# A change to a kernel

A Trainium2 kernel in raw Bass. Each change is traced through the code before it is run; then its result is given, and at the end why.

## The inputs

From the reference program:

~~~python
kernel_name = 'mk_gps_d2_gnn_r8_f8d8bc'
~~~

The reference program's inputs, by name, type and shape:

~~~text
x: float32 [6250, 256]
src: int32 [100000]
dst: int32 [100000]
edge_type_4: int32 [100000]
edge_type_8: int32 [100000]
L0_gnn_weights: float32 [4, 4, 256, 256]
L0_gnn_roots: float32 [4, 256, 256]
L0_gnn_biases: float32 [4, 256]
L0_gnn_ln_gamma: float32 [4, 256]
L0_gnn_ln_beta: float32 [4, 256]
L0_mix_Wqkv: float32 [768, 256]
L0_mix_ln1_g: float32 [256]
L0_mix_ln1_b: float32 [256]
L0_mix_W1: float32 [256, 256]
L0_mix_b1: float32 [256]
L0_mix_W2: float32 [256, 256]
L0_mix_b2: float32 [256]
L0_mix_ln2_g: float32 [256]
L0_mix_ln2_b: float32 [256]
L0_ffn_attention_mask: float32 [8, 1, 1, 512]
L0_ffn_wr: float32 [256, 1]
L0_ffn_br: float32 [1]
L0_ffn_w1: float32 [256, 1024]
L0_ffn_b1: float32 [1024]
L0_ffn_w2: float32 [1024, 256]
L0_ffn_b2: float32 [256]
L1_gnn_weight: float32 [8, 256, 256]
L1_gnn_gamma: float32 [256]
L1_gnn_beta: float32 [256]
L1_mix_wq: float32 [256, 256]
L1_mix_wk: float32 [256, 256]
L1_mix_wv: float32 [256, 256]
L1_mix_wo: float32 [256, 256]
L1_mix_bo: float32 [256]
L1_mix_ln_k_g: float32 [64]
L1_mix_ln_k_b: float32 [64]
L1_mix_ln_v_g: float32 [64]
L1_mix_ln_v_b: float32 [64]
L1_ffn_Wr: float32 [256, 8]
L1_ffn_br: float32 [8]
L1_ffn_W1: float32 [8, 256, 512]
L1_ffn_b1: float32 [8, 512]
L1_ffn_W2: float32 [8, 512, 256]
L1_ffn_b2: float32 [8, 256]
L1_ffn_gamma: float32 [256]
L1_ffn_beta: float32 [256]
~~~

## The kernel

This version passes the check below. Parts that the changes do not touch are left out, as marked.

~~~python
from contextlib import ExitStack
import concourse.bass as bass
from concourse import mybir
ALU = mybir.AluOpType
ACT = mybir.ActivationFunctionType
AX = mybir.AxisListType
F32 = mybir.dt.float32
BF16 = mybir.dt.bfloat16
I32 = mybir.dt.int32
ds = bass.ds
P = 128
N = 6250
D = 256
KH = D // P
E = 100000
NT = -(-N // P)
GT = 7
NG = NT // GT
NP = NT * P
LAST = N - (NT - 1) * P
GR = GT * P
# ... lines 22 to 32 stand in the diff
EP = 125
EC = E // EP
# ... lines 35 to 41 stand in the diff
    def plan(self, banks, rounds):
        base = list(self.used)
# ... lines 44 to 55 left out
def group(resident, g):
    return resident[:, ds(g * (GT * D), GT * D)].rearrange("p (k c) -> p k c", c=D)
def tile_of(resident, g, k, a=0, w=D):
# ... lines 59 to 65 stand in the diff
    eng.reg_load([reg], c.order[0:1, ds(j, 1)])
    return eng.snap(reg, min_val=0, max_val=NT - 1)
def gate(eng, c):
    eng.sem_inc(c.gates[str(eng.engine)], 1)
def transposed(pe, c, src, turn, j0, g, ready=None):
    for h in range(KH):
        for n, (k0, m) in enumerate(CH):
# ... lines 73 to 75 left out
            for k in range(k0, k0 + m):
                last = c.nc.tensor.transpose(c.bank[b][:, (k - k0) * P:(k - k0 + 1) * P], src(k, h), c.ident[:])
            last.then_inc(c.bank_full[b], 1)
def evacuate_transposed(act, c, dst, turn, j0, g, done):
    for h in range(KH):
        for n, (k0, m) in enumerate(CH):
            b, t = turn(j0 + 2 * h + n, g)
            act.wait_ge(c.bank_full[b], t)
            c.nc.scalar.copy(dst[:, h, k0 * P:(k0 + m) * P], c.bank[b][:, 0:m * P]).then_inc(c.bank_free[b], 1)
    act.wait_ge(c.bank_free[b], t + 1)
    act.sem_inc(done, 1)
def stats(dve, c, src, g, s_bn, s_mv):
    for k in range(GT):
        c.nc.vector.bn_stats(c.bn[:, k, :], src(k)).then_inc(s_bn, 1)
# ... lines 90 to 128 left out
        ins = c.nc.vector.tensor_scalar(dst(k), src(k), c.mv[:, k, 0:1], c.rs[:, k:k + 1], ALU.subtract, ALU.mult)
# ... lines 130 to 132 left out
def carver(resident, size=NT * D):
    at = [0]
# ... lines 135 to 146 left out
class Phase:
    def __init__(self, nc, name):
        self.nc, self.name, self.held, self.stack = nc, name, [], ExitStack()
    def sem(self, name):
        self.held.append(self.nc.alloc_semaphore(f"{self.name}_{name}"))
        return self.held[-1]
    def sems(self, names):
        return [self.sem(n) for n in names.split()]
    def sb(self, name, shape, dtype=F32):
        return self.stack.enter_context(self.nc.sbuf_tensor(f"{self.name}_{name}", shape, dtype))
# ... lines 157 to 162 left out
def edge_tables(nc, c, src, dst, et4, et8):
    with Phase(nc, "edges") as ph:
        sb, sem = ph.sb, ph.sem
# ... lines 166 to 170 left out
        cnt = sb("cnt", [P, NT], F32)
        cnt_i = sb("cnt_i", [P, NT], I32)
        nst = sb("nst", [P, NT], F32)
# ... lines 174 to 184 left out
        e0 = sb("e0", [P, SB], F32)
        e0_i = sb("e0_i", [P, SB], I32)
# ... lines 187 to 193 stand in the diff
        valid = c.agg[:, SB * 4 * P:SB * 5 * P].rearrange("p (b s) -> p b s", b=SB)
        row8 = sb("row8", [P, SB * P], I32)
        cut_xn, cut_agg = carver(c.xn[:, SB * 4 * P:], NT * D - SB * 4 * P), carver(c.agg[:, SB * 5 * P:], NT * D - SB * 5 * P)
        of_rel = [cut_xn(EC)[0:EP] for _ in range(REL0)]
        ahead, behind = [cut_agg(EC)[0:EP] for _ in range(REL0)], [cut_agg(EC)[0:EP] for _ in range(REL0)]
        in_first, in_last, own, part, hit = (cut_xn(EC)[0:EP] for _ in range(5))
# ... lines 200 to 202 left out
        upper, lower = sb("upper", [EP, EP], F32), sb("lower", [EP, EP], F32)
        meets = sb("meets", [EP, 4, EP], F32)
        run_counts = sb("run_counts", [EP, 2, REL0], F32)
# ... lines 206 to 213 stand in the diff
        s_ends, s_turned, s_meet, s_extra = (sem(n) for n in ("ends_spread", "ends_turned", "meetings_made", "extras_made"))
        turn = c.ledger.plan([b for b in range(7)] + [7], 1)
        with nc.Block() as block:
            @block.sync
            def _(sp):
                for to, of in ((e_src, src), (e_dst, dst), (e_t4, et4), (e_t8, et8)):
                    sp.dma_start(to[:], of.rearrange("(p n) -> p n", p=EP)).then_inc(s_in, 16)
                sp.wait_ge(s_rec, 4 + 1)
                sp.dma_start(rec_d[0:E, :].rearrange("(p n) f -> p n f", p=EP), e_rec[:]).then_inc(s_recd, 16)
                sp.dma_start(rec_d[E:RECN, :], e_tail[:]).then_inc(s_recd, 16)
                sp.wait_ge(s_ti, 1)
# ... lines 225 to 234 stand in the diff
                nc.gpsimd.iota(step_no[:], [[P, SB]], base=0, channel_multiplier=1,
                               allow_small_or_imprecise_dtypes=True).then_inc(s_iota, 1)
                nc.gpsimd.iota(slot_no[:], [[1, P]], base=0, channel_multiplier=0,
                               allow_small_or_imprecise_dtypes=True).then_inc(s_iota, 1)
                pool.wait_ge(s_recd, 32)
                pool.wait_ge(s_e0, 1)
                for b in range(SB):
                    nc.gpsimd.indirect_dma_start(
                        out=rows[:, b, :], out_offset=None, in_=rec_d,
                        in_offset=bass.IndirectOffsetOnAxis(ap=e0_i[:, b:b + 1], axis=0)).then_inc(s_gat, 16)
            @block.vector
            def _(dve):
                v = nc.vector
                done = [0]
                def then(ins):
                    done[0] += 1
                    ins.then_inc(s_v, 1)
                    dve.wait_ge(s_v, done[0])
# ... lines 253 to 257 left out
                v.tensor_copy(ends_row[:], ends[:].unsqueeze(2).to_broadcast([EP, 2, EP])).then_inc(s_ends, 1)
# ... lines 259 to 271 left out
                v.scalar_tensor_tensor(meets[:, 0, :], first_row, ends[:, 1:2], upper[:], ALU.is_equal, ALU.mult).then_inc(s_meet, 1)
                v.scalar_tensor_tensor(meets[:, 1, :], first_row, ends[:, 0:1], lower[:], ALU.is_equal, ALU.mult).then_inc(s_meet, 1)
                v.scalar_tensor_tensor(meets[:, 2, :], last_row, ends[:, 1:2], upper[:], ALU.is_equal, ALU.mult).then_inc(s_meet, 1)
                v.scalar_tensor_tensor(meets[:, 3, :], last_row, ends[:, 0:1], lower[:], ALU.is_equal, ALU.mult).then_inc(s_meet, 1)
# ... lines 276 to 289 left out
                v.reciprocal(e_rec[:, :, 3].bitcast(F32), own).then_inc(s_rec, 1)
                v.scalar_tensor_tensor(e_rec[:, :, 0], e_t4[:], float(NP), e_src[:], ALU.mult, ALU.add).then_inc(s_rec, 1)
                v.scalar_tensor_tensor(e_rec[:, :, 1], e_t8[:], float(NP), e_src[:], ALU.mult, ALU.add).then_inc(s_rec, 1)
                v.tensor_copy(e_rec[:, :, 2], e_dst[:]).then_inc(s_rec, 1)
                for t in range(1, NT + 1):
                    if t > 1:
                        dve.wait_ge(s_below, t)
                    v.tensor_scalar(hit[:], e_dst[:], float(P * t), 0.0, ALU.is_lt, ALU.add,
                                    accum_out=below[:, t:t + 1]).then_inc(s_below, 1)
# ... lines 299 to 307 stand in the diff
                then(v.scalar_tensor_tensor(key[:], cnt[:], 64.0, no, ALU.mult, ALU.add))
                then(v.tensor_tensor(pairs, over_inner(key[:]), over_outer(key[:]), ALU.is_le))
# ... lines 310 to 313 left out
                then(v.tensor_scalar(over_all[:], rank[:], float(NT), float(1 << 20), ALU.is_equal, ALU.mult))
                then(v.tensor_tensor(incl[:], incl[:], over_all[:], ALU.add))
                then(v.tensor_tensor(pairs, over_inner(rank[:]), over_outer(c.iota[:, 1:NT + 1]), ALU.is_equal))
# ... lines 317 to 323 stand in the diff
                wide = lambda a: a.unsqueeze(1).to_broadcast([P, SB, NT])
                num = step_no[:].unsqueeze(2).to_broadcast([P, SB, NT])
# ... lines 326 to 334 left out
                then(v.tensor_scalar(e0[:], e0[:], float(E), None, ALU.min))
                v.tensor_copy(e0_i[:], e0[:]).then_inc(s_e0, 1)
                then(v.tensor_tensor(left[:], end_f[:], e0[:], ALU.subtract))
# ... lines 338 to 346 stand in the diff
                    for f in (0, 1):
# ... lines 348 to 354 left out
                for b in range(SB):
                    bb, t = turn(1 + b if b < 6 else 7, 0)
                    dve.wait_ge(c.bank_full[bb], t)
                    for f, to in enumerate((c.row4, row8, c.local, c.weight)):
                        ins = v.tensor_copy(to[:, b * P:(b + 1) * P], c.bank[bb][:, f * P:(f + 1) * P])
# ... lines 360 to 365 stand in the diff
                pe.wait_ge(s_ends, 1)
                for n in range(2):
                    ins = nc.tensor.transpose(c.bank[6][0:EP, n * P:n * P + EP], ends_row[:, n, :], c.ident[0:EP, 0:EP])
                ins.then_inc(s_turned, 1)
                pe.wait_ge(s_meet, 4)
                for n in range(2):
                    to = c.bank[7][0:EP, n * REL0:(n + 1) * REL0]
# ... lines 373 to 384 left out
class EdgeSum:
# ... lines 386 to 461 stand in the diff
        for hook in hooks:
            hook(s)
    return after
# ... lines 465 to 469 left out
class Post:
    def __init__(self, nc, c, ph, cut, scratch, vecs, w):
# ... lines 472 to 474 left out
        (self.s_bn, self.s_mv, self.s_root, self.s_u1, self.s_u2, self.s_neg, self.s_exp, self.s_elu, self.s_new, self.s_kept,
         self.s_turned, self.s_xt, self.s_prod, self.s_out, self.s_base) = (ph.sem(f"post_{n}") for n in (
            "partial", "variance", "root_steps", "scaled", "normal", "negative_part", "exp", "elu", "state_made", "state_kept",
            "turned", "xt", "products", "evicted", "base_made"))
        self.s_store = [ph.sem(f"post_stored{j}") for j in range(2)]
    def vector(self, dve, n, t, cols, last=False):
        v, c = self.nc.vector, self.c
# ... lines 482 to 488 stand in the diff
                gate(dve, c)
# ... lines 490 to 512 left out
            if s == 14 and not last:
                dve.wait_ge(self.s_prod, n * 3 - 2)
                v.tensor_tensor(agg, c.bank[1][:, 0:D], self.vecs[:, 2, :], ALU.add).then_inc(self.s_base, 1)
        return after
    def exponential(self, act, n):
        act.wait_ge(self.s_u2, n)
        gate(act, self.c)
        self.nc.scalar.activation(self.ex, self.u, ACT.Relu, scale=-1.0).then_inc(self.s_neg, 1)
        act.wait_ge(self.s_neg, n)
        gate(act, self.c)
        self.nc.scalar.activation(self.ex, self.ex, ACT.Exp, scale=-1.0).then_inc(self.s_exp, 1)
    def tensor(self, pe, n):
        c, t = self.c, self.nc.tensor
        def after(s):
            if s == 11:
                pe.wait_ge(self.s_new, n)
                pe.wait_ge(self.s_out, n * 2)
                gate(pe, c)
                for h in range(KH):
                    ins = t.transpose(c.bank[3][:, h * P:(h + 1) * P], self.xs[:, h * P:(h + 1) * P], c.ident[:])
                ins.then_inc(self.s_turned, 1)
            if s == 12:
                pe.wait_ge(self.s_xt, n)
                pe.wait_ge(self.s_base, n)
                for h in range(KH):
                    ins = t.matmul(c.bank[1][:, 0:D], self.xt[:, h, :], self.w[:, h, REL0 * D:], start=(h == 0), stop=(h == KH - 1))
                ins.then_inc(self.s_prod, 1)
            if s in (13, 14, 15, 16):
                j, h = (s - 13) // KH, (s - 13) % KH
                if s == 15:
                    pe.wait_ge(self.s_base, n + 1)
                ins = t.matmul(c.bank[3 - 2 * j][:], self.xt[:, h, :], self.w[:, h, j * 512:(j + 1) * 512],
                               start=(h == 0), stop=(h == KH - 1))
                if h == KH - 1:
                    ins.then_inc(self.s_prod, 1)
# ... lines 548 to 555 left out
    def way_out(self, act, n, j):
        act.wait_ge(self.s_store[j], n * 16)
        act.wait_ge(self.s_prod, n * 3 + (j - 1))
        self.nc.scalar.copy(self.outs[:, j, :], self.c.bank[3 - 2 * j][:]).then_inc(self.s_out, 1)
# ... lines 560 to 565 left out
class Keys0:
    cols = 1
# ... lines 568 to 570 left out
        self.wt, self.xt, self.er, self.rr, self.v1 = cut(KH, 2 * D), cut(KH, P), cut(D), cut(D), cut(KH, P + 4)
# ... lines 572 to 586 left out
    def sums(self, start, stop):
        return self.nc.tensor.matmul(self.c.bank[2][:, 0:KH * (P + 1)], self.c.ones[:], self.zero, start=start, stop=stop)
# ... lines 589 to 612 left out
    def tensor(self, pe, i, first, second):
        c, t = self.c, self.nc.tensor
        def after(s):
            if s == 3 and first:
                pe.wait_ge(self.s_xt, i * 16 + 16)
                pe.wait_ge(self.s_act, i * 3 + 1)
                gate(pe, c)
                for h in range(KH):
                    ins = t.matmul(c.bank[0][:], self.xt[:, h, :], self.wt[:, h, :], start=(h == 0), stop=(h == KH - 1))
                ins.then_inc(self.s_mm, 1)
            if s == 10 and first:
                pe.wait_ge(self.s_k, i + 1)
                pe.wait_ge(self.s_real, i + 1)
                for h in range(KH):
                    ins = t.matmul(c.bank[2][:, h * (P + 1):(h + 1) * (P + 1)], self.er[:, h * P:(h + 1) * P],
                                   self.v1[:, h, 0:P + 1], start=False, stop=False)
                ins.then_inc(self.s_sum, 1)
# ... lines 630 to 638 left out
    def vector(self, dve, i, first, second):
        v, c = self.nc.vector, self.c
        def after(s):
            if s == 6 and first:
                dve.wait_ge(self.s_act, i * 3 + 4)
                v.scalar_tensor_tensor(self.er, self.er, 1.0, self.rr, ALU.min, ALU.add).then_inc(self.s_k, 1)
                gate(dve, c)
                v.tensor_copy(self.v1[:, :, P:P + 1], c.real[:, ds(i, 1)].unsqueeze(1).to_broadcast([P, KH, 1]))\
                    .then_inc(self.s_real, 1)
        return after
class RowsBehind:
    cols = 2
# ... lines 651 to 680 left out
        self.nc.scalar.activation(self.u, self.u, ACT.Identity, bias=self.shift[:, 0:1], scale=self.rs[:, 0:1])\
# ... lines 682 to 692 left out
class Attend(RowsBehind):
# ... lines 694 to 699 left out
        self.s_x, self.s_q, self.s_den, self.s_rec = (ph.sem(f"attend_{n}") for n in ("loaded", "queries", "denominators", "reciprocals"))
# ... lines 701 to 729 left out
    def tensor(self, pe, i, first, second):
        c, t = self.c, self.nc.tensor
        def after(s):
            if s == 3 and first:
                pe.wait_ge(self.s_xt, i * 16 + 16)
                pe.wait_ge(self.s_act, i * 2 + 1)
                gate(pe, c)
                self.by_columns(self.wq)
            if s == 10 and first:
                pe.wait_ge(self.s_q, i + 1)
                pe.wait_ge(self.s_u, i + 1)
                for h in range(KH):
                    ins = t.matmul(c.bank[2][:, h * (P + 4):(h + 1) * (P + 4)], self.et[:, h, :], self.kv[:, h, :],
                                   start=True, stop=True)
                ins.then_inc(self.s_mm2, 1)
# ... lines 745 to 755 left out
    def vector(self, dve, i, first, second):
        v, c = self.nc.vector, self.c
        def after(s):
# ... lines 759 to 770 left out
            if s == 12 and first:
                both = c.bank[2][:, 0:KH * (P + 4)].rearrange("p (s m) -> p s m", s=KH)
# ... lines 773 to 789 left out
class Feed(RowsBehind):
# ... lines 791 to 828 left out
    def tensor(self, pe, i, first, second):
        c, t = self.c, self.nc.tensor
        def after(s):
            if s == 2 and first:
                pe.wait_ge(self.s_dma, i * 16 + 16)
                pe.wait_ge(self.s_act, i * 2 + 1)
                gate(pe, c)
                self.turn(pe, self.x, c.bank[0])
            if s == 5 and first:
                pe.wait_ge(self.s_xt, i + 1)
                self.by_columns(self.w1)
            if s == 9 and first:
                pe.wait_ge(self.s_act, i * 2 + 3)
                pe.wait_ge(self.s_u, i + 1)
                for h in range(KH):
                    ins = t.matmul(c.bank[2][:, 0:D], self.ht[:, h, :], self.w2[:, h, :], start=(h == 0), stop=(h == KH - 1))
                ins.then_inc(self.s_mm2, 1)
# ... lines 846 to 860 left out
    def vector(self, dve, i, first, second):
        v, c = self.nc.vector, self.c
        def after(s):
# ... lines 864 to 887 left out
def gnn0(nc, c, a):
    W, roots = a["L0_gnn_weights"], a["L0_gnn_roots"]
    with Phase(nc, "gnn0") as ph:
        sb = ph.sb
        msg = sb("msg", [P, SLOTS, D], F32)
# ... lines 893 to 898 stand in the diff
        outs = flat_msg[:, 0:6 * 2 * D].rearrange("p (o n) -> p o n", o=6)
# ... lines 900 to 906 stand in the diff
        s_store = [ph.sem(f"tables_stored{o}") for o in range(6)]
# ... lines 908 to 914 left out
        LASTL = DEPTH - 1
        with nc.Block() as block:
            @block.sync
            def _(sp):
# ... lines 919 to 923 left out
                def vectors(l, bias):
                    for j, (n, at) in enumerate((("L0_gnn_ln_gamma", l), ("L0_gnn_ln_beta", l), ("L0_gnn_biases", bias))):
                        sp.dma_start(vecs[:, j, :], a[n][at:at + 1, :].to_broadcast([P, D])).then_inc(s_vec, 16)
# ... lines 927 to 930 left out
                with sp.Fori(0, NG) as g:
                    for k in range(GT):
                        at = g * GR + k * P
# ... lines 934 to 1030 left out
            def _(act):
# ... lines 1032 to 1035 left out
                def prepare(n, g):
# ... lines 1037 to 1039 left out
                    nc.scalar.copy(stage[:, 0:m * D], c.xn[:, ds(g * (GT * D) + k0 * D, m * D)]).then_inc(s_stage, 1)
# ... lines 1041 to 1046 left out
                def way_out(n, g):
                    k0, m = CH[n]
                    for k in range(k0, k0 + m):
                        for j in range(2):
                            b, t = turn(3 * k + j, g)
                            o = ways[2 * k + j]
                            act.wait_ge(s_store[o], stored(2 * k + j, g))
                            act.wait_ge(c.bank_full[b], t)
                            nc.scalar.copy(outs[:, o, :], c.bank[b][:]).then_inc(s_out, 1)
                            act.wait_ge(s_out, g * (2 * GT) + (2 * k + j + 1))
                            act.sem_inc(c.bank_free[b], 1)
                act.sem_inc(post.s_kept, 1)
                act.sem_inc(post.s_out, 2)
# ... lines 1060 to 1065 left out
                prepare(1, NG - 1)
                way_out(0, NG - 1)
# ... lines 1068 to 1093 stand in the diff
                    pool.wait_ge(s_store[o], NG * per[o] * 16 + 16)
                for l in range(DEPTH):
                    if l:
                        for j in range(2):
                            pool.wait_ge(post.s_store[j], l * NT * 16 + 16)
# ... lines 1099 to 1102 left out
            def _(dve):
                dve.wait_ge(s_vec, 48)
                with dve.Fori(0, NG) as g:
                    for k in range(GT):
                        b, t = turn(3 * k + 2, g)
                        dve.wait_ge(c.bank_full[b], t)
                        nc.vector.tensor_tensor(tile_of(c.agg, g, k), c.bank[b][:, 0:D], vecs[:, 2, :], ALU.add).then_inc(s_root, 1)
                        dve.wait_ge(s_root, g * GT + (k + 1))
                        dve.sem_inc(c.bank_free[b], 1)
                dve.sem_inc(post.s_base, 1)
# ... lines 1113 to 1117 left out
                for l, work in enumerate(behind):
                    work.begin_vector(dve)
                    dve.wait_ge(post.s_base, l * NT + 1)
                    gate(dve, c)
                    edges.vector(dve, l * NT, work.vector(dve, 0, True, False))
# ... lines 1123 to 1129 stand in the diff
                dve.wait_ge(post.s_base, LASTL * NT + 1)
                gate(dve, c)
# ... lines 1132 to 1138 stand in the diff
def spread(dram_vec, n=D):
    return dram_vec.rearrange("(a n) -> a n", a=1).to_broadcast([P, n])
def weights0(nc, c, a, wt):
    nat = c.agg[:, 0:10 * D].rearrange("p (b i) -> p b i", i=D)
    with Phase(nc, "weights0") as ph:
        s_in, = ph.sems("natural_in")
# ... lines 1145 to 1168 left out
def norm0(nc, c, wt):
    with Phase(nc, "norm0") as ph:
        s_bn, s_mv, s_rs, s_tmp, s_nrm, s_out = ph.sems("partial variance rstd sum normal weights_parked")
        with nc.Block() as block:
            @block.sync
            def _(sp):
                sp.dma_start(c.wt_d, wt[:]).then_inc(s_out, 16)
                sp.wait_ge(s_out, 16)
            @block.gpsimd
            def _(pool):
                with pool.Fori(0, NG) as g:
                    rstd(pool, c, g, s_mv, s_rs, s_tmp)
            @block.vector
            def _(dve):
                with dve.Fori(0, NG) as g:
                    stats(dve, c, lambda k: tile_of(c.res, g, k), g, s_bn, s_mv)
                    normalise(dve, c, lambda k: tile_of(c.xn, g, k), lambda k: tile_of(c.res, g, k), g, s_rs, s_nrm)
# ... lines 1186 to 1239 left out
        s_in, s_x1, s_bn, s_mv, s_rs, s_tmp, s_nrm, s_sc, s_scb, s_base, s_yb, s_y = ph.sems(
            "weights_in sum_made partial variance rstd sum normal score score_biased base_made y_biased y_scaled")
# ... lines 1242 to 1301 left out
def select(nc, c, score, take):
    ROUNDS = 64
    with Phase(nc, "select") as ph:
        lo, hi, mid, cnt, up, dn, top = (ph.sb(n, [P, 1]) for n in ("lo", "hi", "mid", "cnt", "up", "dn", "top"))
        junk, above, equal, off, off2, lim = (ph.sb(n, [P, NT]) for n in ("junk", "above", "equal", "off", "off2", "lim"))
        before = ph.sb("before", [P, P])
# ... lines 1308 to 1329 left out
                def then(ins):
                    done[0] += 1
                    ins.then_inc(s_v, 1)
                    dve.wait_ge(s_v, done[0])
# ... lines 1334 to 1378 left out
        s_in, = ph.sems("natural_in")
# ... lines 1380 to 1403 left out
def tables1(nc, c, a, take):
    W = a["L1_gnn_weight"]
    with Phase(nc, "tables1") as ph:
# ... lines 1407 to 1409 left out
        s_in, s_xt, s_half, s_half2, s_xtu, s_copy, s_x2, s_bn, s_mv, s_rs, s_tmp, s_nrm, s_msk = ph.sems(
            "weights_in xt halves_made other_halves_made xt_used copied x_made partial variance rstd sum normal masked")
# ... lines 1412 to 1414 left out
        with nc.Block() as block:
            @block.sync
            def _(sp):
# ... lines 1418 to 1423 left out
                with sp.Fori(0, NG) as g:
                    for k in range(GT):
                        at = ds(g * GR + k * P, P)
# ... lines 1427 to 1480 left out
            def _(dve):
                v = nc.vector
                def norm(g):
# ... lines 1484 to 1493 left out
                    last = stage[:, GT - 1, :]
# ... lines 1495 to 1507 left out
class Keys1:
    HD, NH = 64, 8
    def __init__(self, nc, c, ph, wt):
        self.nc, self.c, self.wt = nc, c, wt
# ... lines 1512 to 1520 left out
    def scalar(self, act, i, first, second):
        if first:
            self.stage(act, i)
        if second:
            act.wait_ge(self.s_sum, i)
            act.wait_ge(self.s_rs, i)
            for n in range(self.NH):
                self.nc.scalar.activation(self.hat[:, n, :], self.c.bank[1][:, n * self.HD:(n + 1) * self.HD], ACT.Identity,
                                          bias=self.shift[:, n:n + 1], scale=self.rs[:, n:n + 1]).then_inc(self.s_hat, 1)
# ... lines 1530 to 1560 left out
    def sums(self, pe, i):
        t, c = self.nc.tensor, self.c
        flat = self.hat[:].rearrange("p i e -> p (i e)")
        pe.wait_ge(self.s_hat, (i + 1) * self.NH + 1)
        for s in range(KH):
            vs = flat[:, D + s * P:D + (s + 1) * P]
            t.matmul(c.bank[2][:, s * P:(s + 1) * P], vs, flat[:, s * P:(s + 1) * P], start=False, stop=False)
            t.matmul(c.bank[2][:, D + s:D + s + 1], vs, c.ones[:, 0:1], start=False, stop=False)
        t.matmul(c.bank[3][:, 0:D], c.ones[:], flat[:, 0:D], start=False, stop=False).then_inc(self.s_sum, 1)
    def tensor(self, pe, i, first, second):
        def after(s):
            if s == 1 and first:
                self.turn(pe, i)
            if s == 8 and second:
                self.sums(pe, i - 1)
            if s == 10 and first:
                self.keys(pe, i)
# ... lines 1578 to 1582 left out
    def vector(self, dve, i, first, second):
        v, c, NH = self.nc.vector, self.c, self.NH
        kv = c.bank[1][:].rearrange("p (i e) -> p i e", i=NH)
        def after(s):
            if s == 13 and first:
                dve.wait_ge(self.s_kv, i + 2)
                for n in range(NH):
                    v.bn_stats(self.bn[:, n, :], kv[:, n, :]).then_inc(self.s_bn, 1)
                dve.wait_ge(self.s_bn, (i + 1) * NH)
                gate(dve, c)
                for n in range(NH):
                    v.bn_aggr(self.mv[:, n, :], self.bn[:, n, :]).then_inc(self.s_mv, 1)
                dve.wait_ge(self.s_mv, (i + 1) * NH)
                inverse_root(dve, c, self.rs[:], self.ve[:], self.tmp[:], self.mv[:, :, 1], self.s_pow, i)
                v.scalar_tensor_tensor(self.shift[:], self.mv[:, :, 0], -1.0, self.rs[:], ALU.mult, ALU.mult)\
                    .then_inc(self.s_rs, 1)
# ... lines 1599 to 1607 stand in the diff
        with nc.Block() as block:
            @block.sync
            def _(sp):
                sp.dma_start(c.row4[:], c.row8_d).then_inc(s_in, 16)
            @block.tensor
            def _(pe):
                keys.begin_tensor(pe)
                for i in range(NT):
                    edges.tensor(pe, i + n0, keys.tensor(pe, i, True, i > 0))
                drain(keys.tensor(pe, NT, False, True))
# ... lines 1618 to 1625 stand in the diff
                gate(pool, c)
# ... lines 1627 to 1629 left out
            def _(dve):
                keys.begin_vector(dve)
                nc.vector.memset(c.agg[:], 0.0).then_inc(s_agg, 1)
# ... lines 1633 to 1647 left out
        s_in, s_v, s_m = ph.sems("weights_in vector_steps factors_made")
# ... lines 1649 to 1663 left out
                def then(ins):
                    done[0] += 1
                    ins.then_inc(s_v, 1)
                    dve.wait_ge(s_v, done[0])
# ... lines 1668 to 1704 left out
def batch_norm(nc, c, a, scale):
    with Phase(nc, "batch") as ph:
        sq = ph.sb("sq", [P, GT, D])
        acc, mean, gam, eps, power = (ph.sb(n, [P, D]) for n in ("acc", "mean", "gam", "eps", "power"))
        s_in, s_acc, s_v, s_cen, s_msk, s_sq, s_squ, s_p, s_mean = ph.sems(
            "gamma_in accumulated vector_steps centred masked squares squares_used pool_steps mean_made")
        turn = c.ledger.plan([0], NG)
        turn2 = c.ledger.plan([1], NG)
        with nc.Block() as block:
# ... lines 1714 to 1743 left out
            def _(dve):
# ... lines 1745 to 1762 left out
                with dve.Fori(0, NG) as g:
# ... lines 1764 to 1766 left out
                    last = tile_of(c.agg, g, GT - 1)
# ... lines 1768 to 1780 left out
def mix1_main(nc, c, a, scale, mx, total):
    with Phase(nc, "mix1") as ph:
        stage, nrm = ph.sb("stage", [P, GT, D]), ph.sb("norm", [P, GT, D])
        xt = ph.sb("xt", [P, KH, GR])
        bias, bo = ph.sb("bias", [P, 1, D]), ph.sb("bo", [P, 1, D])
# ... lines 1786 to 1884 left out
        s_in, s_v, s_e, s_w, s_bc = ph.sems("weights_in vector_steps differences_made shares_made exponentials")
# ... lines 1886 to 1909 left out
                def then(ins):
                    done[0] += 1
                    ins.then_inc(s_v, 1)
                    dve.wait_ge(s_v, done[0])
# ... lines 1914 to 1952 left out
def experts(nc, c, a, chosen, share, out):
    with Phase(nc, "experts") as ph:
# ... lines 1955 to 1957 left out
        u = ph.sb("rows", [P, GT, D])
# ... lines 1959 to 1962 left out
        (s_in, s_w, s_stage, s_u, s_y, s_bn, s_mv, s_rs, s_tmp, s_nrm, s_gam, s_bet, s_out, s_store) = ph.sems(
            "weights_in weighted staged rows_biased rows_summed partial variance rstd sum normal gamma beta rows_done stored")
        with nc.Block() as block:
            @block.sync
            def _(sp):
# ... lines 1968 to 1987 left out
                at = (NG - 1) * GR
# ... lines 1989 to 2021 left out
            def _(dve):
# ... lines 2023 to 2032 left out
                with dve.Fori(0, NG) as g:
# ... lines 2034 to 2044 left out
                    v.tensor_tensor(u[:], u[:], vec[:, 1:2, :].to_broadcast([P, GT, D]), ALU.add).then_inc(s_bet, 1)
# ... lines 2046 to 2051 left out
def program(nc, a, out):
# ... lines 2053 to 2055 left out
    with ctx:
        sb = lambda n, s, d: ctx.enter_context(nc.sbuf_tensor(n, s, d))
        c.sem = lambda n: ctx.enter_context(nc.semaphore(n))
        c.ledger = Ledger()
        c.bank = [ctx.enter_context(nc.psum_tensor(f"bank{b}", [P, 512], F32)) for b in range(8)]
        c.bank_full = [c.sem(f"bank_full{b}") for b in range(8)]
# ... lines 2062 to 2068 stand in the diff
        c.agg = sb("sums", [P, NT * D], F32)
        c.ident = sb("ident", [P, P], F32)
        c.ones = sb("ones", [P, P], F32)
        c.iota = sb("iota", [P, P], F32)
# ... lines 2073 to 2077 left out
        c.rs = sb("rs", [P, GT], F32)
        c.row_no = sb("row_no", [P, 1], F32)
# ... lines 2080 to 2086 stand in the diff
        c.tl_d = nc.dram_tensor("step_tiles", (SB * P,), I32, kind="Internal").ap()
        c.row8_d = nc.dram_tensor("table_rows_1", (P, SB * P), I32, kind="Internal").ap()
# ... lines 2089 to 2092 left out
        c.xt_d = nc.dram_tensor("first_norm_columns", (NT, P, KH * P), F32, kind="Internal").ap()
        c.x_d = nc.dram_tensor("first_rows", (NP, D), F32, kind="Internal").ap()
# ... lines 2095 to 2105 stand in the diff
            mx, scale, total = small("mx", [P, KH, D]), small("scale", [P, D]), small("total", [P, D])
            chosen, share = small("chosen", [1, 2], I32), small("share", [P, 2])
            ffn0(nc, c, a, score)
            select(nc, c, score, take)
            with nc.sbuf_tensor("acc1", [P, 4 * P + KH], F32) as acc:
                with nc.sbuf_tensor("wt1", [P, KH, 2 * D], F32) as wt:
# ... lines 2112 to 2114 left out
                with nc.sbuf_tensor("nat1", [P, 2, D], F32) as nat, nc.sbuf_tensor("wo1", [P, KH, D], F32) as wo:
# ... lines 2116 to 2121 left out
def constants(nc, c, x):
    s_x, s_pad, s_c, s_v, s_free = (c.sem(n) for n in ("x_in", "pad_cleared", "constants_made", "ident_cleared", "real_step"))
# ... lines 2124 to 2170 left out
~~~

## The check

Each version is built for the chip and then run in the instruction-level simulator with its race detector on. The run must end, and the outputs must be finite and agree with the reference within bounds. A version can fail by a data race, a semaphore race, a deadlock, NaN or inf, wrong values, a read of memory that it has not written, or a refusal by the build. The simulator fills memory that was never written with NaN and refuses most reads of bytes that still belong to an earlier tile.

## Change 1, to the kernel above

~~~diff
--- before.py
+++ after.py
@@ -22,11 +22,10 @@
 CH = ((0, 4), (4, 3))
 DEPTH, REL0, REL1 = 4, 4, 8
 EPS = 1e-5
-JOIN = 1
 SLOTS = 17
-SUMS = SLOTS // JOIN
-PARTS = ((0, 6), (6, 6), (12, 5))
-TILES_AT = SUMS - 6
+SCALAR_SLOTS = ((1, 3, 5, 7), (9, 11, 13, 15))
+VECTOR_SLOTS = tuple(s for s in range(SLOTS) if not any(s in part for part in SCALAR_SLOTS))
+TILES_AT = 11
 STEPS = NT * SLOTS
 SUM_SLOTS = 4
 SB = -(-STEPS // P)
@@ -35,7 +34,7 @@
 RECN = E + P
 KK = N // 2 - 1
 BIG = 1.0e30
-assert (E + NT * (JOIN * P - 1)) // P <= STEPS and NG * GT == NT and EP * EC == E
+assert (E + NT * (P - 1)) // P <= STEPS and NG * GT == NT and EP * EC == E
 class Ledger:
     def __init__(self):
         self.used = [0] * 8
@@ -59,7 +58,7 @@
     return resident[:, ds(g * (GT * D) + (k * D + a), w)]
 def body_tiles(eng, c, n):
     regs = c.regs[n % 2]
-    eng.reg_load(regs, c.body_row[0:1, ds(n % NT * (SUMS + 1), SUMS + 1)])
+    eng.reg_load(regs, c.body_row[0:1, ds(n % NT * (SLOTS + 1), SLOTS + 1)])
     return [eng.snap(r, min_val=0, max_val=NT - 1) for r in regs]
 def ranked_tile(eng, c, j):
     reg = c.rank_reg[str(eng.engine)]
@@ -187,7 +186,6 @@
         left = sb("left", [P, SB], F32)
         low = sb("low", [P, SB], F32)
         tile_i = sb("tile_i", [P, SB], I32)
-        step_row = sb("step_row", [1, STEPS], I32)
         rows = c.xn[:, 0:SB * 4 * P].bitcast(I32).rearrange("p (b n) -> p b n", b=SB)
         slot_no = sb("slot_no", [P, P], F32)
         plane = c.agg[:, 0:SB * 4 * P].rearrange("p (b f s) -> p b f s", b=SB, f=4)
@@ -206,8 +204,8 @@
         extra = sb("extra", [EP, 2, REL0], F32)
         two_runs = sb("two_runs", [EP, 1], F32)
         rec_d = c.rec_d
-        s_in, s_rec, s_recd, s_gat, s_tl, s_row, s_tr = (sem(n) for n in (
-            "edges_in", "records_made", "records_stored", "records_gathered", "step_tiles_stored", "step_tiles_loaded", "rows_stored"))
+        s_in, s_rec, s_recd, s_gat, s_tl, s_tr = (sem(n) for n in (
+            "edges_in", "records_made", "records_stored", "records_gathered", "step_tiles_stored", "tile_row_loaded"))
         s_below, s_v, s_pl, s_iota, s_e0, s_ti, s_meta = (sem(n) for n in (
             "below_counted", "edge_vector_steps", "planes_made", "iotas_made", "step_starts_made",
             "step_tiles_made", "planes_copied"))
@@ -225,10 +223,11 @@
                 sp.dma_start(c.tl_d.rearrange("(b p) -> p b", p=P), tile_i[:],
                              allow_slow_non_contiguous=True).then_inc(s_tl, 16)
                 sp.wait_ge(s_tl, 16)
-                sp.dma_start(step_row[:], c.tl_d[0:STEPS].rearrange("(a s) -> a s", a=1)).then_inc(s_row, 16)
+                sp.dma_start(c.body_row[:].rearrange("p (i n) -> p i n", n=SLOTS + 1)[:, :, 0:SLOTS],
+                             c.tl_d[0:STEPS].rearrange("(a i n) -> a i n", a=1, n=SLOTS)).then_inc(s_tr, 16)
                 sp.wait_ge(s_meta, 4 * SB)
                 sp.dma_start(c.row8_d, row8[:]).then_inc(s_tr, 16)
-                sp.wait_ge(s_tr, 16)
+                sp.wait_ge(s_tr, 32)
             @block.gpsimd
             def _(pool):
                 nc.gpsimd.memset(e_tail[:], 0).then_inc(s_rec, 1)
@@ -299,9 +298,9 @@
                 dve.wait_ge(c.bank_full[0], 1)
                 then(v.tensor_copy(start[:], c.bank[0][:, 0:NT + 1]))
                 then(v.tensor_tensor(cnt[:], start[:, 1:NT + 1], start[:, 0:NT], ALU.subtract))
-                then(v.tensor_scalar(cnt_i[:], cnt[:], float(JOIN * P - 1), None, ALU.add))
-                then(v.tensor_scalar(cnt_i[:], cnt_i[:], (JOIN * P).bit_length() - 1, None, ALU.arith_shift_right))
-                then(v.tensor_scalar(nst[:], cnt_i[:], float(JOIN), None, ALU.mult))
+                then(v.tensor_scalar(cnt_i[:], cnt[:], float(P - 1), None, ALU.add))
+                then(v.tensor_scalar(cnt_i[:], cnt_i[:], 7, None, ALU.arith_shift_right))
+                then(v.tensor_copy(nst[:], cnt_i[:]))
                 over_inner = lambda a: a.unsqueeze(1).to_broadcast([P, NT, NT])
                 over_outer = lambda a: a.unsqueeze(2).to_broadcast([P, NT, NT])
                 no = c.iota[:, 0:NT]
@@ -317,7 +316,7 @@
                 then(v.tensor_tensor(pairs2, pairs, over_inner(no), ALU.mult))
                 then(v.tensor_reduce(key[:], pairs2, AX.X, ALU.add))
                 then(v.tensor_copy(c.order[:], key[0:1, :]))
-                ends_of = c.body_row[:].rearrange("p (i n) -> p i n", n=SUMS + 1)[:, :, SUMS]
+                ends_of = c.body_row[:].rearrange("p (i n) -> p i n", n=SLOTS + 1)[:, :, SLOTS]
                 then(v.tensor_copy(ends_of[:, 0:1], key[0:1, 0:1]))
                 then(v.tensor_copy(ends_of[:, 1:NT], key[0:1, 0:NT - 1]))
                 dve.wait_ge(s_iota, 2)
@@ -338,9 +337,6 @@
                 then(v.tensor_scalar(low[:], tile_f[:], float(P), -1.0, ALU.mult, ALU.add))
                 for b in range(SB):
                     then(v.tensor_scalar(valid[:, b, :], slot_no[:], left[:, b:b + 1], None, ALU.is_lt))
-                dve.wait_ge(s_row, 16)
-                then(v.tensor_copy(c.body_row[:].rearrange("p (i n) -> p i n", n=SUMS + 1)[:, :, 0:SUMS],
-                                   step_row[:].rearrange("p (i n j) -> p i n j", n=SUMS, j=JOIN)[:, :, :, 0]))
                 dve.wait_ge(s_gat, 16 * SB)
                 recs = rows[:].rearrange("p b (s f) -> p b s f", f=4)
                 for b in range(SB):
@@ -360,6 +356,8 @@
                         ins.then_inc(s_meta, 1)
                     dve.wait_ge(s_meta, 4 * (b + 1))
                     dve.sem_inc(c.bank_free[bb], 1)
+                then(v.tensor_scalar(c.less[:].rearrange("p (i k) -> p i k", i=NT),
+                                     c.weight[:, 0:STEPS].rearrange("p (i s) -> p i s", i=NT)[:, :, 1:SLOTS:2], -1.0, None, ALU.mult))
                 dve.sem_inc(c.bank_free[0], 1)
             @block.tensor
             def _(pe):
@@ -386,76 +384,76 @@
     def __init__(self, nc, c):
         self.nc, self.c = nc, c
         self.landed = [c.sem(f"message{s}_landed") for s in range(SLOTS)]
-        self.hot_begun, self.hot_ready, self.summed, self.added = (
-            c.sem(n) for n in ("hot_begun", "hot_made", "steps_summed", "steps_added"))
+        self.hot_ready, self.away_ready, self.act_hot_ready, self.summed, self.added = (
+            c.sem(n) for n in ("hot_made", "distances_made", "scalar_hot_made", "steps_summed", "steps_added"))
         self.tiles = None
-    def use(self, msg, hot, rows, weighted):
-        self.msg, self.hot, self.rows, self.weighted = msg, hot, rows, weighted
-    def sums(self, n, p):
-        return self.c.bank[4 + (n * SUMS + p) % SUM_SLOTS][:, 0:D]
+    def use(self, msg, hot, away, rows, weighted):
+        self.msg, self.hot, self.away, self.rows, self.weighted = msg, hot, away, rows, weighted
+    def sums(self, n, s):
+        return self.c.bank[4 + (n * SLOTS + s) % SUM_SLOTS][:, 0:D]
     def gpsimd(self, pool, n, table):
         for s in range(SLOTS):
-            if n and s % JOIN == 0:
-                pool.wait_ge(self.summed, (n - 1) * SUMS + s // JOIN + 1)
+            if n:
+                pool.wait_ge(self.summed, (n - 1) * SLOTS + s + 1)
             at = n % NT * SLOTS + s
             self.nc.gpsimd.indirect_dma_start(
                 out=self.msg[:, s, :], out_offset=None, in_=table,
                 in_offset=bass.IndirectOffsetOnAxis(ap=self.rows[:, at:at + 1], axis=0)).then_inc(self.landed[s], 16)
-    def begin_hots(self, dve, n, k):
-        s0, w = PARTS[k]
-        at = n % NT * SLOTS + s0
+    def one_hot(self, n, s):
+        at, c = n % NT * SLOTS + s, self.c
+        to, local, weight = self.hot[:, s, :], c.local[:, at:at + 1], c.weight[:, at:at + 1]
+        if self.weighted:
+            ins = self.nc.vector.tensor_scalar(to, c.iota[:], local, weight, ALU.is_equal, ALU.mult)
+        else:
+            ins = self.nc.vector.tensor_scalar(to, c.iota[:], local, None, ALU.is_equal)
+        ins.then_inc(self.hot_ready, 1)
+    def scalar_hots(self, act, n, h):
+        c, slots, made = self.c, SCALAR_SLOTS[h], (2 * n + h) * len(SCALAR_SLOTS[0])
         if n:
-            dve.wait_ge(self.summed, (n - 1) * SUMS + -(-(s0 + w) // JOIN))
-        self.nc.vector.tensor_tensor(self.hot[:, s0:s0 + w, :], self.c.iota[:].unsqueeze(1).to_broadcast([P, w, P]),
-                                     self.c.local[:, at:at + w].unsqueeze(2).to_broadcast([P, w, P]), ALU.is_equal)\
-            .then_inc(self.hot_begun if self.weighted else self.hot_ready, 1)
-    def end_hots(self, dve, n, k):
-        if not self.weighted:
-            return
-        s0, w = PARTS[k]
-        at = n % NT * SLOTS + s0
-        to = self.hot[:, s0:s0 + w, :]
-        dve.wait_ge(self.hot_begun, n * len(PARTS) + k + 1)
-        self.nc.vector.tensor_tensor(to, to, self.c.weight[:, at:at + w].unsqueeze(2).to_broadcast([P, w, P]), ALU.mult)\
-            .then_inc(self.hot_ready, 1)
+            act.wait_ge(self.summed, (n - 1) * SLOTS + slots[-1] + 1)
+        if made:
+            act.wait_ge(self.act_hot_ready, made)
+        for k, s in enumerate(slots):
+            at = n % NT * SLOTS + s
+            self.nc.scalar.activation(self.away[:, k, :], c.iota[:], ACT.Abs, bias=c.local[:, at:at + 1], scale=-1.0)\
+                .then_inc(self.away_ready, 1)
+        act.wait_ge(self.away_ready, made + len(slots))
+        for k, s in enumerate(slots):
+            at, odd = n % NT * SLOTS + s, n % NT * (SLOTS // 2) + s // 2
+            if self.weighted:
+                bias, scale = c.weight[:, at:at + 1], c.less[:, odd:odd + 1]
+            else:
+                bias, scale = c.ones[:, 0:1], -1.0
+            self.nc.scalar.activation(self.hot[:, s, :], self.away[:, k, :], ACT.Relu, bias=bias, scale=scale)\
+                .then_inc(self.act_hot_ready, 1)
     def begin_vector(self, dve, n):
-        for k in range(len(PARTS)):
-            self.begin_hots(dve, n, k)
-            self.end_hots(dve, n, k)
+        for s in VECTOR_SLOTS:
+            self.one_hot(n, s)
         self.tiles = body_tiles(dve, self.c, n)
     def vector(self, dve, n, after, last=False):
         tiles = self.tiles
-        for p in range(SUMS):
-            dve.wait_ge(self.summed, n * SUMS + p + 1)
-            if n or p:
-                dve.wait_ge(self.added, n * SUMS + p)
-            at = self.c.agg[:, ds(tiles[p] * D, D)]
-            self.nc.vector.tensor_tensor(at, at, self.sums(n, p), ALU.add).then_inc(self.added, 1)
-            if not last:
-                for k, (s0, w) in enumerate(PARTS):
-                    if (s0 + w - 1) // JOIN == p:
-                        self.begin_hots(dve, n + 1, k)
-            for s in range(p * JOIN, (p + 1) * JOIN):
-                after(s)
-            if not last:
-                if p == TILES_AT:
-                    self.tiles = body_tiles(dve, self.c, n + 1)
-                for k, (s0, w) in enumerate(PARTS):
-                    if (s0 + w - 1) // JOIN == p:
-                        self.end_hots(dve, n + 1, k)
+        for s in range(SLOTS):
+            dve.wait_ge(self.summed, n * SLOTS + s + 1)
+            if n or s:
+                dve.wait_ge(self.added, n * SLOTS + s)
+            at = self.c.agg[:, ds(tiles[s] * D, D)]
+            self.nc.vector.tensor_tensor(at, at, self.sums(n, s), ALU.add).then_inc(self.added, 1)
+            if s in VECTOR_SLOTS and not last:
+                self.one_hot(n + 1, s)
+            after(s)
+            if s == TILES_AT and not last:
+                self.tiles = body_tiles(dve, self.c, n + 1)
     def tensor(self, pe, n, after):
         for s in range(SLOTS):
-            p = s // JOIN
-            for k, (s0, w) in enumerate(PARTS):
-                if s == s0:
-                    pe.wait_ge(self.hot_ready, n * len(PARTS) + k + 1)
-            if s % JOIN == 0 and n * SUMS + p >= SUM_SLOTS:
-                pe.wait_ge(self.added, n * SUMS + p - SUM_SLOTS + 1)
+            if s in VECTOR_SLOTS:
+                pe.wait_ge(self.hot_ready, n * len(VECTOR_SLOTS) + VECTOR_SLOTS.index(s) + 1)
+            else:
+                made = [u for part in SCALAR_SLOTS for u in part]
+                pe.wait_ge(self.act_hot_ready, n * len(made) + made.index(s) + 1)
+            if n * SLOTS + s >= SUM_SLOTS:
+                pe.wait_ge(self.added, n * SLOTS + s - SUM_SLOTS + 1)
             pe.wait_ge(self.landed[s], n * 16 + 16)
-            ins = self.nc.tensor.matmul(self.sums(n, p), self.hot[:, s, :], self.msg[:, s, :],
-                                        start=(s % JOIN == 0), stop=(s % JOIN == JOIN - 1))
-            if s % JOIN == JOIN - 1:
-                ins.then_inc(self.summed, 1)
+            self.nc.tensor.matmul(self.sums(n, s), self.hot[:, s, :], self.msg[:, s, :], start=True, stop=True).then_inc(self.summed, 1)
             after(s)
 def both(*hooks):
     def after(s):
@@ -482,7 +480,7 @@
         agg, state = c.agg[:, ds(t * D, D)], c.xn[:, ds(t * D, D)]
         def after(s):
             if s == 0:
-                dve.wait_ge(c.edges.added, n * SUMS)
+                dve.wait_ge(c.edges.added, n * SLOTS)
                 gate(dve, c)
                 v.bn_stats(self.bn, agg).then_inc(self.s_bn, 1)
                 dve.wait_ge(self.s_bn, n)
@@ -893,6 +891,7 @@
         hot = sb("hot0", [P, SLOTS, P], F32)
         w = sb("w0", [P, KH, (REL0 + 1) * D], F32)
         vecs = sb("vecs", [P, 3, D], F32)
+        away = sb("away", [P, len(SCALAR_SLOTS[0]), P], F32)
         own = sb("own", [P, 2 * D + 16], F32)
         xt = hot[:].rearrange("p s e -> p (s e)")[:, 0:KH * GR].rearrange("p (h r) -> p h r", h=KH)
         flat_msg = msg[:].rearrange("p s d -> p (s d)")
@@ -900,7 +899,7 @@
         stage = flat_msg[:, 6 * 2 * D:]
         scratch = carver(c.res)
         edges = c.edges = EdgeSum(nc, c)
-        edges.use(msg, hot, c.row4, True)
+        edges.use(msg, hot, away, c.row4, True)
         post = Post(nc, c, ph, cutter(own), scratch, vecs, w)
         s_w, s_xt, s_out, s_root, s_stage, s_tabs, s_vec, s_keep, s_res, s_turned0, s_turned1 = ph.sems(
             "weights_in xt_ready tile_made roots_made staged layer_tables vectors_in first_rows_kept residual_in columns_kept columns_kept_too")
@@ -1068,26 +1067,38 @@
                 way_out(1, NG - 1)
                 for kept in s_turned:
                     act.wait_ge(kept, NG * 32 + 32)
+                act.wait_ge(s_root, NT)
+                for h in range(2):
+                    edges.scalar_hots(act, 0, h)
                 act.wait_ge(s_keep, 32)
                 for l, work in enumerate(behind):
                     work.begin_scalar(act)
                     work.scalar(act, 0, True, False)
+                    for h in range(2):
+                        edges.scalar_hots(act, l * NT + 1, h)
                     for i in range(1, NT):
                         n = i + l * NT
                         t = ranked_tile(act, c, i - 1)
                         work.scalar(act, i, True, True)
                         post.exponential(act, n)
+                        edges.scalar_hots(act, n + 1, 0)
                         post.turned(act, n, t)
-                        for j in range(2):
-                            post.way_out(act, n, j)
+                        post.way_out(act, n, 0)
+                        edges.scalar_hots(act, n + 1, 1)
+                        post.way_out(act, n, 1)
                     t = ranked_tile(act, c, NT - 1)
                     post.exponential(act, (l + 1) * NT)
                     work.scalar(act, NT, False, True)
                     post.turned(act, (l + 1) * NT, t)
                     for j in range(2):
                         post.way_out(act, (l + 1) * NT, j)
+                for h in range(2):
+                    edges.scalar_hots(act, LASTL * NT + 1, h)
                 for n in range(LASTL * NT + 1, DEPTH * NT + 1):
                     post.exponential(act, n)
+                    for h in range(2):
+                        if n + 1 < DEPTH * NT:
+                            edges.scalar_hots(act, n + 1, h)
             @block.gpsimd
             def _(pool):
                 for o in range(6):
@@ -1123,7 +1134,7 @@
                     dve.wait_ge(s_vec, l * 48 + 96)
                     for i in range(1, NT):
                         n = i + l * NT
-                        edges.vector(dve, n, both(post.vector(dve, n, edges.tiles[SUMS], work.cols), work.vector(dve, i, True, True)))
+                        edges.vector(dve, n, both(post.vector(dve, n, edges.tiles[SLOTS], work.cols), work.vector(dve, i, True, True)))
                     t = ranked_tile(dve, c, NT - 1)
                     drain(both(post.vector(dve, (l + 1) * NT, t, work.cols), work.vector(dve, NT, False, True)))
                     work.end_vector(dve)
@@ -1132,7 +1143,7 @@
                 edges.vector(dve, LASTL * NT, nothing)
                 dve.wait_ge(s_vec, LASTL * 48 + 96)
                 for n in range(LASTL * NT + 1, DEPTH * NT):
-                    edges.vector(dve, n, post.vector(dve, n, edges.tiles[SUMS], 1, last=True), last=(n == DEPTH * NT - 1))
+                    edges.vector(dve, n, post.vector(dve, n, edges.tiles[SLOTS], 1, last=True), last=(n == DEPTH * NT - 1))
                 t = ranked_tile(dve, c, NT - 1)
                 drain(post.vector(dve, DEPTH * NT, t, 1, last=True))
                 dve.wait_ge(post.s_new, DEPTH * NT)
@@ -1599,9 +1610,9 @@
         return after
 def gnn1(nc, c, wt, acc):
     with Phase(nc, "gnn1") as ph:
-        msg, hot = ph.sb("msg", [P, SLOTS, D]), ph.sb("hot", [P, SLOTS, P])
+        msg, hot, away = ph.sb("msg", [P, SLOTS, D]), ph.sb("hot", [P, SLOTS, P]), ph.sb("away", [P, len(SCALAR_SLOTS[0]), P])
         edges = c.edges
-        edges.use(msg, hot, c.row4, False)
+        edges.use(msg, hot, away, c.row4, False)
         keys = Keys1(nc, c, ph, wt)
         s_in, s_agg, s_acc = ph.sems("rows_in sums_cleared sums_read")
         n0 = DEPTH * NT
@@ -1618,8 +1629,13 @@
                 keys.end_tensor(pe)
             @block.scalar
             def _(act):
+                for h in range(2):
+                    edges.scalar_hots(act, n0, h)
                 for i in range(NT + 1):
                     keys.scalar(act, i, i < NT, i > 0)
+                    for h in range(2):
+                        if i + 1 < NT:
+                            edges.scalar_hots(act, n0 + i + 1, h)
             @block.gpsimd
             def _(pool):
                 pool.wait_ge(s_in, 16)
@@ -2062,7 +2078,7 @@
         c.bank_free = [c.sem(f"bank_free{b}") for b in range(8)]
         c.gates = {str(e.engine): c.sem(f"waits_passed_{n}") for n, e in
                    (("pe", nc.tensor), ("act", nc.scalar), ("dve", nc.vector), ("pool", nc.gpsimd), ("sp", nc.sync))}
-        c.regs = [[nc.vector.alloc_register(f"tile{n}_{u}") for u in range(SUMS + 1)] for n in range(2)]
+        c.regs = [[nc.vector.alloc_register(f"tile{n}_{u}") for u in range(SLOTS + 1)] for n in range(2)]
         c.rank_reg = {str(e.engine): e.alloc_register("ranked") for e in (nc.vector, nc.scalar, nc.sync)}
         c.res = sb("residual", [P, NT * D], F32)
         c.xn = sb("state", [P, NT * D], F32)
@@ -2080,7 +2096,7 @@
         c.real = sb("real", [P, NT], F32)
         c.meta = sb("meta", [P, SB * P, 2], F32)
         c.local, c.weight = c.meta[:, :, 0], c.meta[:, :, 1]
-        c.body_row = sb("body_row", [1, NT * (SUMS + 1)], I32)
+        c.body_row = sb("body_row", [1, NT * (SLOTS + 1)], I32)
         c.row4 = sb("row4", [P, SB * P], I32)
         c.order = sb("order", [1, NT], I32)
         c.rec_d = nc.dram_tensor("edge_records", (RECN, 4), I32, kind="Internal").ap()
@@ -2095,11 +2111,13 @@
         c.tabs = [nc.dram_tensor(f"tables0_{n}", (REL0 * NP, D), F32, kind="Internal").ap() for n in range(2)]
         c.tab1_d = nc.dram_tensor("tables1", (REL1 * NP, D), F32, kind="Internal").ap()
         constants(nc, c, a["x"])
-        edge_tables(nc, c, a["src"], a["dst"], a["edge_type_4"], a["edge_type_8"])
-        with nc.sbuf_tensor("wt", [P, KH, 5 * D], F32) as wt:
-            weights0(nc, c, a, wt)
-            norm0(nc, c, wt)
-        gnn0(nc, c, a)
+        with nc.sbuf_tensor("less", [P, NT * (SLOTS // 2)], F32) as less:
+            c.less = less
+            edge_tables(nc, c, a["src"], a["dst"], a["edge_type_4"], a["edge_type_8"])
+            with nc.sbuf_tensor("wt", [P, KH, 5 * D], F32) as wt:
+                weights0(nc, c, a, wt)
+                norm0(nc, c, wt)
+            gnn0(nc, c, a)
         with ExitStack() as l1:
             small = lambda n, s, d=F32: l1.enter_context(nc.sbuf_tensor(n, s, d))
             score, take = small("score", [P, NT]), small("take", [P, NT])
~~~

### Trace

1. The hunks in order.
- Constants: `JOIN`, `SUMS`, `PARTS` go; `SCALAR_SLOTS` (odd slots 1..15, two halves of four), `VECTOR_SLOTS` (nine even slots), `TILES_AT = 11`.
- The assert and `body_tiles`: `SLOTS + 1` = 18 registers, as before.
- `edge_tables` buffers: `step_row` and `s_row` go; a DMA writes `c.body_row` directly, counted on `s_tr`, whose final wait becomes 32.
- Counting: constants 127 and 7, then a copy.
- The DVE copy into `body_row` and its wait on `s_row` go; `c.less` is made at the end of the DVE stream.
- `EdgeSum`: even one-hots on DVE (`hot_ready`), odd ones on ACT (`away_ready`, `act_hot_ready`, buffer `away`); PE waits change.
- `Post.vector`: rename only.
- `gnn0`: `away` is allocated; ACT calls `scalar_hots` at many points.
- `gnn1`: `away`, and ACT calls.
- `program`: `less` lives around `edge_tables` to `gnn0`.

2. Does the direct DMA into `body_row` collide with `ends_of`? The DMA writes columns 0..16 of each 18-wide row, while `ends_of` is column 17, so the bytes are disjoint. Both `ends_of` writes go through `then(...)`, which waits, and stand ahead of the step-tile work that SP awaits with `sp.wait_ge(s_ti, 1)`. The source, 833 words of `c.tl_d`, has landed after `sp.wait_ge(s_tl, 16)`.

3. Two DMAs now raise `s_tr`. The Trainium skill, in its DMA page, warns that an intermediate count on a shared semaphore does not say which transfer landed. The only wait is `sp.wait_ge(s_tr, 32)`, the full total of both. Registers are loaded from `body_row` only in the later `gnn0` block.

4. `P * 1 - 1` is 127 and `(128).bit_length() - 1` is 7, so the counting is numerically the same; multiplying by 1.0 equals the copy.

5. Who writes `c.less`? It is viewed [128, 49, 8]; the input view is 49 by 17, sliced `1:SLOTS:2`, giving 8. Slot 1 maps to index 0 and slot 15 to 7, matching `s // 2`. Every weight copy is covered by `dve.wait_ge(s_meta, 4 * (b + 1))`, which reaches 28 at b = 6. The write is closed by `then`, before the block ends.

6. Arithmetic of the ACT one-hot. First `Abs(-iota + local)` = d; then `Relu(-w*d + w)`. At d = 0 this is w, at d = 1 exactly 0, and beyond that negative, clamped to 0, for w >= 0. The weight is a reciprocal of a count. Unweighted it is `Relu(1 - d)`. An empty slot must hold a local that no iota value equals; the equality test already relied on that, and its lines are left out. An integer outside 0..127 gives 0. Bias and scale are [P,1] fp32 SBUF columns, which the ScalarE page permits as pointer operands.

7. Counts at PE. DVE makes nine per step, so slot 0 of step n waits for 9n + 1 and slot 16 for 9n + 9. ACT makes eight: slot 1 waits for 8n + 1, slot 15 for 8n + 8. Made in that order by one engine each.

8. Is every step number prepared once on ACT? Step 0 comes before the loop. For l = 0: 1, then i = 1..48 prepares 2..49. For l = 1: 50, then 51..98. For l = 2: 99, then 100..147. Then 148, and the last loop gives 149..195. `gnn1` gives 196, then 197..244. No gap and no duplicate, so `made = (2n + h) * 4` equals the true count.

9. Hazards on `hot` and `away`. Half 0 of step n waits for `summed` at (n-1)*17 + 8, so slots 1..7 have been read; half 1 waits for +16. An even slot s is rewritten by DVE only after its own `summed` wait. `away` is reused after `act_hot_ready >= made`, when all earlier Relus have finished; reads of it wait for `away_ready >= made + 4`.

10. Initial use: `xt` occupies 1792 of the 2176 columns of `hot`, that is slots 0..13. ACT waits for both `s_turned` semaphores, then `act.wait_ge(s_root, NT)`, 49 root additions. Each addition follows a PE product's `bank_full`; ACT's own `way_out` has waited for the other products. PE matmuls complete in program order, so `xt` is no longer read.

11. Could the ACT waits close a cycle? Take n in the middle. ACT runs `work.scalar(i, True, True)`, `exponential(n)`, then half 0 of n + 1, which needs PE past slot 7 of n. PE needs the odd hots of n, made one trip earlier, and work hooks fed by the scalar call already issued. DVE needs only additions through slot 3 for slot 7's sum bank. No later ACT instruction appears in the printed lines.

12. Half 1 needs slot 15 of n, before `way_out(n, 1)`. PE's hook at 11 needs `s_new` n and `s_out` 2n, from the preceding trip's copies; the hook at 12 needs `s_xt` n, from `turned(n)`, already issued. Hooks 13 and 14 write bank 3, and `way_out(n, 0)` comes after. The pair needing `way_out(n, 1)` is issued after slots 15 and 16, and the next `s_out` wait is at slot 11 of n + 1. DVE's step 14 awaits `s_prod` 3n - 2, issued at slot 12. The order holds.

13. Layer starts: after `work.scalar(0, True, False)`, ACT waits for slots 7 and 15 of step 49l. PE has only first-part hooks there. For l > 0 the gathers need stored tables, whose copies ACT has finished in the preceding tail. The final layer has only `exponential(n)`, whose input DVE makes in step n.

14. `gnn1`: PE's `sums(i - 1)` at slot 8 needs hats from `scalar(i, ...)`, issued before `scalar_hots(n0 + i + 1)`. `keys` at slot 10 has lines left out; what ACT gives it would come from `scalar(i, ...)`, also issued earlier. No cycle is visible.

15. Space in `gnn0`. Three residents 150,528; ident, ones, iota 1,536; meta 7,168; row4 3,584; body_row 3,528; order and real 392: 166,736. Phase: msg 17,408, hot 8,704, w 10,240, vecs 3,072, away 2,048, own 2,112, less 1,568: 45,152. The sum is 211,888 against 212,992 if exactly 208 KiB is usable, leaving 1,104. `rs` and `row_no` add 32; `bn` and `mv`, at six and two words per tile, about 224. Five declaration lines are left out, so the total cannot be completed; small ones fit. `gnn1` adds 2,048 without `less`, also with lines left out.

16. No ordering or arithmetic fault stands. The riskiest new access is ACT's rewrite of `hot` while PE consumes the preceding step; `act.wait_ge(self.summed, (n - 1) * SLOTS + slots[-1] + 1)` closes it. The residual risk is SBUF space, then a hidden hook. The forecast is that it passes.

Verdict before the run: it passes the check (chance of passing: 77 in 100).

### Result

The version passed the check. It also gave the right result on a Trainium2 chip.

## Why change 1 passed

A near version failed with a data race:

~~~text
RaceCondition: Single-core race (core 0)
WRITE(gnn0_hot0) without proper synchronization with prior op READ(gnn0_hot0) which is PE instruction #447, but this WRITE is only synchronized with PE instructions through #445.
Prior Instruction I-4492 :  PE Matmult out=[dt.float32@bank2_set:[[512, 128], [1, 256]]] in=[dt.float32@gnn0_w0_set+2304:[[2560, 128], [1, 256]], dt.float32@gnn0_hot0_set+1664:[[2176, 128], [1, 128]]] start_tensor_calc=False stop_tensor_calc=True tile_size=(128, 128) tile_position=(0, 0)  update:S[bank_full2]++1
[cut]
~~~

From that version to this one:

~~~diff
--- before.py
+++ after.py
@@ -1068,4 +1068,5 @@
                 for kept in s_turned:
                     act.wait_ge(kept, NG * 32 + 32)
+                act.wait_ge(s_root, NT)
                 for h in range(2):
                     edges.scalar_hots(act, 0, h)
~~~

The weakest place is the first odd one-hot write. In `gnn0`, `xt` is a view of `hot`: 2 × 896 = 1792 columns, slots 0 to 13, read by PE while the tables and root products are made. `act.wait_ge(s_root, NT)` stands before `edges.scalar_hots(act, 0, h)`.

The near version lacks only that line. Its message names a PE read of `gnn0_hot0` at offset 1664 = 896 + 6 × 128: half 1, tile 6 of a group, and also column 0 of slot 13. The weight offset 2304 = 1280 + 1024 is the root block of half 1, and the output is 256 columns of bank 2, so this is a root product. The writer is not named; ACT's Relu into slot 13 is likely.

ACT's `way_out` waits only for the two table products of each tile (`for j in range(2)`); the root product, bank `turn(3 * k + 2, g)`, is drained by DVE. That fits an order reaching #445 but not #447. DVE waits for `bank_full`, then its addition raises `s_root`, so a count of 49 follows all 49 root products. The rule that the write needs an ordering with that read comes from the message.

For later steps, the wait on `self.summed` in `scalar_hots` orders the rewrite of `hot`. The simulator run and the chip run both passed.

The trace in hindsight. Step 10 decided it: it found `xt` under slots 0 to 13 and closed the reuse with `act.wait_ge(s_root, NT)`, the very line whose absence raced. Step 16 ranked the steady rewrite of `hot` as riskiest instead; the near version's run shows the first rewrite was a real race without its wait. Recounting the step numbers 0 to 244, the `summed` thresholds +8 and +16, and 211,888 bytes leaves them unchanged. Step 3 is wrong in one word: registers are not loaded from `body_row` only in `gnn0`, because `gnn1` needs one-hots for steps 196 to 244 and the printed callers of `one_hot` also call `body_tiles`; that block is later too, so the conclusion holds. Step 6 is loose: the `Abs` pass and the unweighted `Relu` take their scale as the immediate -1.0, not as a column. Steps 6, 14 and 15 rested partly on left-out lines (locals of empty slots, `keys`, small declarations). The pass settles the space doubt, and shows that this program ends and gives right values under the check's inputs.

To carry over. When an engine newly writes a buffer whose bytes an earlier stage used under another name, list every reader of the old view and check that the new writer waits for each, including products that a different engine drains.
